# A change to a kernel

A Trainium2 kernel in raw Bass. Each change is traced through the code before it is run; then its result is given, and at the end why.

## The inputs

From the reference program:

~~~python
kernel_name = 'mk_dlrm_tower_d1_rec_r8_f79c23'
~~~

The reference program's inputs, by name, type and shape:

~~~text
r_dense_features: float32 [2048, 128]
ids: int32 [2048, 26]
tbl_0: float32 [1000, 128]
tbl_1: float32 [12500, 128]
tbl_2: float32 [1000, 128]
tbl_3: float32 [125000, 128]
tbl_4: float32 [1250, 128]
tbl_5: float32 [1000, 128]
tbl_6: float32 [12500, 128]
tbl_7: float32 [12500, 128]
tbl_8: float32 [1000, 128]
tbl_9: float32 [1250, 128]
tbl_10: float32 [1250, 128]
tbl_11: float32 [1000, 128]
tbl_12: float32 [1000, 128]
tbl_13: float32 [1250, 128]
tbl_14: float32 [12500, 128]
tbl_15: float32 [1000, 128]
tbl_16: float32 [12500, 128]
tbl_17: float32 [1000, 128]
tbl_18: float32 [12500, 128]
tbl_19: float32 [12500, 128]
tbl_20: float32 [1000, 128]
tbl_21: float32 [1000, 128]
tbl_22: float32 [1250, 128]
tbl_23: float32 [1000, 128]
tbl_24: float32 [1250, 128]
tbl_25: float32 [1000, 128]
W_top1: float32 [607, 512]
b_top1: float32 [512]
W_top2: float32 [512, 256]
b_top2: float32 [256]
W_top3: float32 [256, 1]
~~~

## The kernel

This version passes the check below. Lines that stand in the diff are not repeated here, as marked.

~~~python
import numpy as np
import concourse.bass as bass
# ... lines 3 to 27 stand in the diff
        pairs += [(r, s) for r in range(r0, r0 + BAND) for s in range(r0 + BAND - 1, SIDE)]
    pairs.append((SIDE - 1, SIDE - 1))
    for i in range(BAND - 1):
        pairs += [(r0 + i, s) for r0 in range(0, SIDE - 1, BAND) for s in range(r0 + i, r0 + BAND - 1)]
    return pairs
def pair_rows():
    rows = []
    for r, s in pair_list():
        a, b = sorted((ORDER[r], ORDER[s + 1]))
        rows.append(DIM + a * FEATURES - a * (a + 1) // 2 + (b - a - 1))
    assert len(set(rows)) == PAIRS
    return rows
def dlrm_tower(nc, dense, ids_gathered, ids_looked_up, tables, w1_dense, w1_pairs, b1, w2, b2, w3, out):
    fp32, fp32r = mybir.dt.float32, mybir.dt.float32r
    i32, i16, u32 = mybir.dt.int32, mybir.dt.int16, mybir.dt.uint32
    ALU, ACT = mybir.AluOpType, mybir.ActivationFunctionType
# ... lines 44 to 187 stand in the diff
        zeroed, const_ready = sem("zeroed"), sem("const_ready")
        hot_used = sem("hot_used")
        embeds_done = sem("embeds_done")
# ... lines 191 to 199 stand in the diff
        h2_ready = sem("h2_ready")
        y_ready = sem("y_ready")
        w_high = sem("w_high")
        stage_zeroed, w1_sum = sem("stage_zeroed"), sem("w1_sum")
        mix_zeroed = sem("mix_zeroed")
        table_low = sem("table_low")
        hot_ready = sem("hot_ready")
        turn_done = sem("turn_done")
        dense_low = sem("dense_low")
        z_low = sem("z_low")
        h1_low = sem("h1_low")
        w_low = sem("w_low")
        block = ctx.enter_context(nc.Block())
        def wait(engine, semaphore, count):
            if count > 0:
                engine.wait_ge(semaphore, count)
        def run(parts):
# ... lines 217 to 275 stand in the diff
                    .then_inc(lids_in[k % LIDS], 16)
            def drow(t):
                use = GROUP_NO[t, len(GROUP[t]) - 1]
                wait(sp, embeds_done, use - ROW_SLOTS + 1)
                sp.dma_start(rows[:, use % ROW_SLOTS, len(GROUP[t][-1]) - 1, :], dense[t * TILE:(t + 1) * TILE, :]) \
                    .then_inc(dense_in[t % 2], 16)
            def weights_load():
                sp.dma_start(w1_stage[:, 0, :], w1_pairs[0:128, :]).then_inc(weights_in, 16)
                sp.dma_start(w1_stage[:, 1, :], w1_pairs[128:256, :]).then_inc(weights_in, 16)
                sp.wait_ge(stage_zeroed, 1)
                sp.dma_start(w1_stage[0:KCH[2], 2, :], w1_pairs[256:PAIRS, :]).then_inc(weights_in, 16)
                sp.dma_start(w1_stage[:, 3, :], w1_dense[0:DIM, :]).then_inc(weights_in, 16)
                sp.dma_start(w1_stage[:, 4, :], w1_dense[DIM:2 * DIM, :]).then_inc(weights_in, 16)
                sp.dma_start(w2_stage[:, :, :], w2.rearrange("(c p) n -> p c n", p=128)).then_inc(weights_in, 16)
                sp.dma_start(w3_sb[:, :], w3).then_inc(weights_in, 16)
                sp.dma_start(b1_sb[:, :], b1).then_inc(weights_in, 16)
                sp.dma_start(b2_sb[:, :], b2).then_inc(weights_in, 16)
            sp.dma_start(gather_ids[:, 0, :], ids_gathered[:, 0, :]).then_inc(first_ids_in, 16)
            run({"load": load, "lids": load_lids, "drow": drow, "weights_load": weights_load})
        @block.gpsimd
        def _(pool):
            pool.memset(ident[:, :], 0.0).then_inc(zeroed, 1)
            pool.iota(row_number_i[:, :], pattern=[[1, CHUNKS]], base=0, channel_multiplier=CHUNKS) \
                .then_inc(zeroed, 1)
            pool.wait_ge(zeroed, 2)
# ... lines 301 to 312 stand in the diff
                    for q, f in enumerate(group):
                        if f < FEATURES - 1:
                            g = f - FEWEST
                            pool.indirect_dma_start(
                                out=rows[:, use % ROW_SLOTS, q, :], out_offset=None, in_=tables[GATHERED[g]],
                                in_offset=bass.IndirectOffsetOnAxis(ap=gather_ids[:, t, g:g + 1], axis=0),
                            ).then_inc(rows_in[use % ROW_SLOTS], 16)
        def rows_landed(use):
            return 16 * sum(len([f for f in GROUP[t][e] if f < FEATURES - 1])
                            for t, e in GROUP_USES[use % ROW_SLOTS:use + 1:ROW_SLOTS])
# ... lines 323 to 347 stand in the diff
                pe.wait_ge(rows_in[n % ROW_SLOTS], rows_landed(n))
                if e == len(GROUP[t]) - 1:
                    pe.wait_ge(dense_in[t % 2], 16 * (t // 2 + 1))
                wait_emb_bank(pe, use)
# ... lines 352 to 397 stand in the diff
                    pe.matmul(bank, w1l[0:k, c, cols], high, start=False, stop=False)
                    last = pe.matmul(bank, w1h[0:k, c, cols], low, start=False, stop=(c == 2))
# ... lines 400 to 492 stand in the diff
            def z(u, c):
# ... lines 494 to 510 stand in the diff
                act.wait_ge(mlp_full, mlp_use[use] + 1)
# ... lines 512 to 520 stand in the diff
                    act.wait_ge(w1_sum, 1)
                if j < 4:
                    act.activation(w1h[:, j, :], w1_stage[:, j, :], ACT.Copy).then_inc(w_high, 1)
# ... lines 524 to 545 stand in the diff
            def embed(t, e):
                if e < len(GROUP[t]) - 1:
                    return
                use, n = ("embed", t, e), len(GROUP[t][e])
                dve.wait_ge(emb_placed, placed[use])
# ... lines 551 to 567 stand in the diff
                    dve.wait_ge(weights_in, 16 * 9)
                    dve.tensor_tensor(w1_stage[:, 3, :], w1_stage[:, 3, :], w1_stage[:, 4, :], ALU.add) \
                        .then_inc(w1_sum, 1)
                dve.wait_ge(w_high, j + 1)
                if j < 4:
                    dve.tensor_tensor(w1l[:, j, :], w1_stage[:, j, :], w1h[:, j, :].bitcast(fp32), ALU.subtract) \
                        .then_inc(w_low, 1)
                else:
                    half = slice(2 * (j - 4), 2 * (j - 4) + 2)
                    dve.tensor_tensor(w2l[:, half, :], w2_stage[:, half, :], w2h[:, half, :].bitcast(fp32),
                                      ALU.subtract).then_inc(w_low, 1)
            dve.memset(w1_stage[:, 2, :], 0.0).then_inc(stage_zeroed, 1)
# ... lines 580 to 586 stand in the diff
    ids = np.asarray(inputs["ids"])
    w1 = np.asarray(inputs["W_top1"])
    low_ids = np.ascontiguousarray(ids[:, LOOKED_UP].T).view(np.int16)[:, 0::2]
    arrays = {
        "dense": np.ascontiguousarray(inputs["r_dense_features"]),
        "ids_gathered": np.ascontiguousarray(ids[:, GATHERED].reshape(-1, 128, len(GATHERED)).transpose(1, 0, 2)),
        "ids_looked_up": np.ascontiguousarray(low_ids),
        "w1_dense": np.ascontiguousarray(np.concatenate([w1[:DIM], w1[DIM + PAIRS:]])),
        "w1_pairs": np.ascontiguousarray(w1[pair_rows()]),
        "b1": np.ascontiguousarray(np.asarray(inputs["b_top1"]).reshape(-1, 128).T),
        "w2": np.ascontiguousarray(inputs["W_top2"]),
        "b2": np.ascontiguousarray(np.asarray(inputs["b_top2"]).reshape(-1, 128).T),
        "w3": np.ascontiguousarray(np.asarray(inputs["W_top3"]).reshape(-1, 128).T),
    }
    for t in range(TABLES):
# ... lines 602 to 608 stand in the diff
    dlrm_tower(nc, ap["dense"], ap["ids_gathered"], ap["ids_looked_up"],
               [ap[f"table{t}"] for t in range(TABLES)], ap["w1_dense"], ap["w1_pairs"],
               ap["b1"], ap["w2"], ap["b2"], ap["w3"], out)
    return run_bass_kernel_spmd(nc, [arrays], core_ids=[0]).results[0]["y"]
~~~

## The check

Each version is built for the chip and then run in the instruction-level simulator with its race detector on. The run must end, and the outputs must be finite and agree with the reference within bounds. A version can fail by a data race, a semaphore race, a deadlock, NaN or inf, wrong values, a read of memory that it has not written, or a refusal by the build. The simulator fills memory that was never written with NaN and refuses most reads of bytes that still belong to an earlier tile.

## Change 1, to the kernel above

~~~diff
--- before.py
+++ after.py
@@ -3,25 +3,19 @@
 from concourse import mybir
 from contextlib import ExitStack
 BATCH, DIM, TABLES = 2048, 128, 26
-AT = {"high": 0.1, "low": 0.0, "wload": -0.626, "hots": 0.001, "g0": 0.053, "g1": 0.352, "gs": 0.159,
-      "gb": 0.083, "turn": 0.06, "pairs": 0.072, "w0": 0.108, "ws": 0.049, "z0": 0.854, "uz0": 0.574,
-      "uz1": 0.9, "l1o": 0.111, "l1s": 0.03, "l2o": 0.289, "l2s": 0.059, "l3o": 0.05, "ul1o": 0.125,
-      "ul1s": 0.045, "ul2o": 0.074, "ul2s": 0.086, "ul3o": 0.173, "look": 0.026, "em": -0.398, "em1": -0.035,
-      "es": 0.341, "e0": -0.333, "e1": 0.074, "e2": 0.653, "e3": 1.083, "ug0": 0.009, "ug1": 0.358,
-      "z6": 0.862, "em14": 0.034, "em15": -0.06, "upairs": 0.127}
 VOCAB = [1000, 12500, 1000, 125000, 1250, 1000, 12500, 12500, 1000, 1250, 1250, 1000, 1000, 1250,
          12500, 1000, 12500, 1000, 12500, 12500, 1000, 1000, 1250, 1000, 1250, 1000]
 FEATURES = TABLES + 1
 PAIRS = FEATURES * (FEATURES - 1) // 2
 HIDDEN1, HIDDEN2 = 512, 256
-BLOCK_LOOKUPS = [10] * 6 + [11] * 2
+BLOCK_LOOKUPS = [11] * 4
 LOOKUPS, FEWEST = max(BLOCK_LOOKUPS), min(BLOCK_LOOKUPS)
 LOOKED_UP = [t for t in range(TABLES) if VOCAB[t] == 1000][:LOOKUPS]
 ORDER = [t + 1 for t in LOOKED_UP] + [t + 1 for t in range(TABLES) if t not in LOOKED_UP] + [0]
 GATHERED = [f - 1 for f in ORDER[FEWEST:-1]]
 SIDE = FEATURES - 1
 BAND = 5
-BLOCK = 256
+BLOCK = 512
 def pair_list():
     pairs = []
     for r0 in range(0, SIDE - 1, BAND):
@@ -44,144 +38,152 @@
     TILE = 128
     TILES = BATCH // TILE
     BLOCKS = BATCH // BLOCK
-    UNITS = [(t, 2) for t in range(0, TILES - 2, 2)] + [(TILES - 2, 1), (TILES - 1, 1)]
-    UNIT_OF = {t + i: u for u, (t, n) in enumerate(UNITS) for i in range(n)}
+    IN_BLOCK = BLOCK // TILE
+    UNITS = [(t, 2) for t in range(0, TILES, 2)]
     def grouped(features):
         n = -(-len(features) // 4)
         return [features[len(features) * e // n:len(features) * (e + 1) // n] for e in range(n)]
-    GROUP = [grouped(list(range(BLOCK_LOOKUPS[t * TILE // BLOCK], FEATURES))) for t in range(TILES)]
+    GROUP = [grouped(list(range(BLOCK_LOOKUPS[t // IN_BLOCK], FEATURES))) for t in range(TILES)]
     GROUP_USES = [(t, e) for t in range(TILES) for e in range(len(GROUP[t]))]
     GROUP_NO = {use: n for n, use in enumerate(GROUP_USES)}
-    ROW_SLOTS = 7
+    ROW_SLOTS = 5
     WARM_UP = 22
     CHUNKS = 8
     HALF = 16
-    BURSTS = 2
     KCH = [128, 128, PAIRS - 256, DIM]
     N1, N2 = HIDDEN1 // 128, HIDDEN2 // 128
-    HOTS = 8
-    RAW, LIDS = 6, 4
+    HOTS = 6
+    LIDS = 2
     LOOKS = [(b, i) for b in range(BLOCKS) for i in range(BLOCK_LOOKUPS[b])]
-    ACT_CHUNKS = (3, 7)
     timed = []
     def at(time, *step):
         timed.append((time, len(timed), step))
+    FIRST, LENGTH, GROUP_TIME = 90.0, 84.0, 5.0
+    def begins(b):
+        return 3.0 if b == 0 else 3.0 + FIRST + LENGTH * (b - 1)
+    def ends(b):
+        return begins(b) + (FIRST if b == 0 else LENGTH)
     def look_time(k, h):
         b, i = LOOKS[k]
-        return b - 1 + (i + h / 2) / BLOCK_LOOKUPS[b] + (AT["look"] if b else 0.0)
+        if b == 0:
+            return 9.0 + 4.5 * (i + h / 2)
+        return begins(b) + 0.6 + 6.4 * (i + h / 2)
     def embed_time(t, e):
-        return ((AT["e0"], AT["e1"], AT["e2"], AT["e3"])[t] if t < 4 else t / 2 + AT["em"]) + AT["es"] * e / len(GROUP[t]) + (AT["em1"] if t % 2 else 0.0) + (
-            AT["em14"] if t == TILES - 2 else AT["em15"] if t == TILES - 1 else 0.0)
+        g = GROUP_NO[t, e] - GROUP_NO[t // IN_BLOCK * IN_BLOCK, 0]
+        return begins(t // IN_BLOCK) + GROUP_TIME * (g + 1) + 2.9
     for i in range(LOOKUPS):
-        at(-1.6 + 0.1 * i if i >= RAW else -2.0 + i / 100, "load", i)
-        at(-1.1 + 0.1 * i - AT["high"] if i >= 2 else -1.5 + i / 100, "high", i)
-        at(-1.1 + 0.1 * i + AT["low"] if i >= 2 else -1.35 + 0.05 * i, "low", i)
-    at(AT["wload"], "weights_load")
+        at(-20 + i, "load", i)
+        at(-8 + 0.1 * i if i < 2 else look_time(i - 2, 1) - 0.1, "high", i)
+        at(-7 + 0.1 * i if i < 2 else look_time(i - 2, 1) + 0.1, "low", i)
+    at(-5, "weights_load")
     for k in range(len(LOOKS)):
-        at(look_time(k - LIDS, 1) + 0.002 if k >= LIDS else -2.005 + k / 100, "lids", k)
+        at(look_time(k - LIDS, 1) + 2.0 if k >= LIDS else -30 + k, "lids", k)
+        at(look_time(k - 1, 1) + 0.02 if k else -6.5, "hots", k, 0)
+        at(look_time(k, 0) + 0.02 if k else -6.4, "hots", k, 1)
         for h in range(2):
-            at(look_time(k - 1, h) + AT["hots"] if k >= 1 else -1.4 + h / 50, "hots", k, h)
             at(look_time(k, h), "look", k, h)
+        at(look_time(k, 1) + 0.01, "look_out", k)
     for t in range(TILES):
         for e in range(len(GROUP[t])):
             at(embed_time(t, e), "embed", t, e)
         before = GROUP_NO[t, len(GROUP[t]) - 1] - ROW_SLOTS
-        at(embed_time(*GROUP_USES[before]) + 0.001 if before >= 0 else -1.9, "drow", t)
-        begin = t // 2 + (AT["g1"] if t % 2 else AT["g0"])
-        if t >= TILES - 2:
-            begin = t // 2 + (AT["ug1"] if t % 2 else AT["ug0"])
-        for n in (2 * t, 2 * t + 1):
-            for h in range(BURSTS):
-                at(begin + AT["gs"] * (n % 2) + AT["gb"] * h, "gram", n, h)
-            at(begin + AT["gs"] * (n % 2) + AT["gb"] * (BURSTS - 1), "gram_out", n)
-        at(begin + AT["gs"] + AT["gb"] * (BURSTS - 1) + AT["turn"], "turn", t)
-        at(begin + AT["gs"] + AT["gb"] * (BURSTS - 1) + AT["turn"] + AT["pairs" if t < TILES - 1 else "upairs"], "pairs", t)
+        at(embed_time(*GROUP_USES[before]) + 0.1 if before >= 0 else -3, "drow", t)
+    for b in range(BLOCKS):
+        first = b * IN_BLOCK
+        last_rows = embed_time(first + IN_BLOCK - 1, len(GROUP[first]) - 1)
+        at(last_rows - 4.6, "gram", first)
+        at(last_rows - 2.8, "gram", first + 1)
+        at(last_rows - 0.4, "gram", first + 2)
+        at(last_rows + 0.4, "gram", first + 3)
+        at(last_rows - 2.7, "turn", first)
+        at(last_rows - 0.3, "turn", first + 1)
+        at(last_rows + 1.1, "turn", first + 2)
+        at(last_rows + 1.2, "turn", first + 3)
+        at(last_rows + 1.15, "pairs", first)
+        at(last_rows + 1.25, "pairs", first + 1)
+        after = ends(b)
+        at(after + 2.0, "pairs", first + 2)
+        at(after + 2.1, "pairs", first + 3)
+        u = first // 2
+        if b < BLOCKS - 1:
+            plan = [(0.3, 5.0, 2.5, 19.0, 3.0, 27.0), (29.0, 33.0, 3.0, 47.0, 3.0, 55.0)]
+        else:
+            plan = [(0.3, 2.5, 1.5, 9.2, 1.5, 13.0), (8.8, 12.2, 1.5, 18.5, 1.5, 22.0)]
+        for v, (z_at, l1_at, l1_step, l2_at, l2_step, l3_at) in enumerate(plan):
+            for c in range(2):
+                at(after + z_at + 0.1 * c, "z", u + v, c)
+            for n in range(N1):
+                at(after + l1_at + l1_step * n, "l1", u + v, n)
+            for n in range(N2):
+                at(after + l2_at + l2_step * n, "l2", u + v, n)
+            at(after + l3_at, "l3", u + v)
     for j in range(6):
-        at(AT["w0"] + AT["ws"] * j, "weights", j)
-    for u, (t, count) in enumerate(UNITS):
-        if count == 2:
-            begin, x = t // 2 + (AT["z0"] if t < TILES - 4 else AT["z6"]), ""
-        else:
-            begin, x = t // 2 + (AT["uz1"] if t % 2 else AT["uz0"]), "u"
-        for c in range(2):
-            at(begin + 0.02 * c, "z", u, c)
-            at(begin + 0.02 * c, "z_out", u, c)
-        for n in range(N1):
-            at(begin + AT[x + "l1o"] + AT[x + "l1s"] * n, "l1", u, n)
-            at(begin + AT[x + "l1o"] + AT[x + "l1s"] * n, "h1_out", u, n)
-        begin += AT[x + "l1o"] + AT[x + "l1s"] * 3
-        for n in range(N2):
-            at(begin + AT[x + "l2o"] + AT[x + "l2s"] * n, "l2", u, n)
-        at(begin + AT[x + "l3o"] + AT[x + "l2o"] + AT[x + "l2s"], "l3", u)
+        at(58 + 2 * j, "weights", j)
     STEPS = [step for _, _, step in sorted(timed)]
-    def pair_of_looks(k):
-        first = k - LOOKS[k][1] % 2
-        return first, min(first + 1, k - LOOKS[k][1] + len([1 for b, _ in LOOKS if b == LOOKS[k][0]]) - 1)
+    STEP_NO = {step: i for i, step in enumerate(STEPS)}
     emb_bank_of, emb_before = {}, {}
-    last_step = [None] * 3
-    through = [-3, -2, -1]
+    last_step, through = [None] * 3, [-3, -2, -1]
     for now, s in enumerate(STEPS):
-        if s[0] == "embed" or (s[0] == "look" and s[2] == 0 and pair_of_looks(s[1])[0] == s[1]):
+        if s[0] == "embed" or (s[0] == "look" and s[2] == 0):
             i = through.index(min(through))
-            assert through[i] < now
             emb_bank_of[s], emb_before[s] = i, last_step[i]
-            last_step[i] = s if s[0] == "embed" else ("look", pair_of_looks(s[1])[1], 1)
-            through[i] = STEPS.index(last_step[i])
+            last_step[i] = s
+            through[i] = now if s[0] == "embed" else STEP_NO["look_out", s[1]]
+    placed = {s: i + 1 for i, s in enumerate(s for s in STEPS if s[0] in ("embed", "look_out"))}
     mlp_uses = [s for s in STEPS if s[0] in ("z", "l1", "l2", "l3")]
     mlp_use = {s: i for i, s in enumerate(mlp_uses)}
-    placed = {s: i + 1 for i, s in enumerate(s for s in STEPS if s[0] == "embed" or (
-        s[0] == "look" and s[2] == 1 and pair_of_looks(s[1])[1] == s[1]))}
-    over_raw = [s for s in placed if s[1] >= (BLOCK_LOOKUPS[0] if s[0] == "look" else 2)][0]
+    for u in range(2, len(UNITS)):
+        for t in (2 * u, 2 * u + 1):
+            assert STEP_NO["l1", u - 2, N1 - 1] < STEP_NO["embed", t, len(GROUP[t]) - 1]
     ctx = ExitStack()
     with ctx:
         def sb(name, shape, dt=fp32):
             return ctx.enter_context(nc.sbuf_tensor(name, shape, dt))
         def sem(name):
             return ctx.enter_context(nc.semaphore(name))
-        def banks(name, n):
-            return [ctx.enter_context(nc.psum_tensor(f"{name}{i}", [128, 512], fp32)) for i in range(n)]
+        def banks(name, n, width=1):
+            return [ctx.enter_context(nc.psum_tensor(f"{name}{i}", [128, 512 * width], fp32)) for i in range(n)]
         ident = sb("ident", [128, 128])
-        emb_at = nc.sbuf_base
-        emb = sb("emb", [128, 2 * BLOCK, FEATURES])
-        raw = nc.alloc_sbuf_tensor_at("raw", [128, RAW, CHUNKS * DIM], fp32, offset=emb_at + BLOCK * FEATURES * 4)
+        emb = sb("emb", [128, BLOCK, FEATURES])
+        UNIT = 2 * TILE
         room_at = nc.sbuf_base
-        room = sb("room", [128, 2 * (N1 + 3) * BLOCK])
-        h1h = nc.alloc_sbuf_tensor_at("h1h", [128, N1, BLOCK], fp32r, offset=room_at)
-        h1l = nc.alloc_sbuf_tensor_at("h1l", [128, N1, BLOCK], fp32r, offset=room_at + N1 * BLOCK * 4)
-        zh_at = room_at + 2 * N1 * BLOCK * 4
-        zh = nc.alloc_sbuf_tensor_at("zh", [128, 3, BLOCK], fp32r, offset=zh_at)
-        zl = nc.alloc_sbuf_tensor_at("zl", [128, 3, BLOCK], fp32r, offset=zh_at + 3 * BLOCK * 4)
-        h2 = nc.alloc_sbuf_tensor_at("h2", [128, N2, BLOCK], fp32, offset=zh_at)
+        room = sb("room", [128, 2 * (N1 + 3) * UNIT])
+        h1h = nc.alloc_sbuf_tensor_at("h1h", [128, N1, UNIT], fp32r, offset=room_at)
+        h1l = nc.alloc_sbuf_tensor_at("h1l", [128, N1, UNIT], fp32r, offset=room_at + N1 * UNIT * 4)
+        zh_at = room_at + 2 * N1 * UNIT * 4
+        zh = nc.alloc_sbuf_tensor_at("zh", [128, 3, UNIT], fp32r, offset=zh_at)
+        zl = nc.alloc_sbuf_tensor_at("zl", [128, 3, UNIT], fp32r, offset=zh_at + 3 * UNIT * 4)
+        h2 = sb("h2", [128, N2, UNIT])
         w1_stage = nc.alloc_sbuf_tensor_at("w1_stage", [128, 5, HIDDEN1], fp32, offset=room_at)
         w2_stage = nc.alloc_sbuf_tensor_at("w2_stage", [128, N1, HIDDEN2], fp32, offset=room_at + 5 * HIDDEN1 * 4)
+        table_at = nc.sbuf_base
+        table_hl = sb("table_hl", [128, LOOKUPS, 2, CHUNKS * DIM], fp32r)
+        raw = nc.alloc_sbuf_tensor_at("raw", [128, LOOKUPS, 2, CHUNKS * DIM], fp32, offset=table_at)
         rows = sb("rows", [128, ROW_SLOTS, 4, DIM])
-        table_hl = sb("table_hl", [128, LOOKUPS, 2, CHUNKS * DIM], fp32r)
         hot = sb("hot", [128, HOTS, BLOCK], fp32r)
         lids = sb("lids", [128, LIDS, BLOCK], i16)
-        dense_h = sb("dense_h", [128, 2, BLOCK], fp32r)
-        dense_l = sb("dense_l", [128, 2, BLOCK], fp32r)
+        dense_h = sb("dense_h", [128, 2, UNIT], fp32r)
+        dense_l = sb("dense_l", [128, 2, UNIT], fp32r)
         w1h = sb("w1h", [128, 4, HIDDEN1], fp32r)
         w1l = sb("w1l", [128, 4, HIDDEN1], fp32r)
         w2h = sb("w2h", [128, N1, HIDDEN2], fp32r)
         w2l = sb("w2l", [128, N1, HIDDEN2], fp32r)
         pairs = sb("pairs", [128, 2, PAIRS])
-        gram_sb = sb("gram_sb", [128, SIDE, 32])
-        turned = sb("turned", [128, SIDE, 32])
+        turned = sb("turned", [128, 2, SIDE, 32])
         gather_ids = sb("gather_ids", [128, TILES, len(GATHERED)], i32)
         w3_sb = sb("w3_sb", [128, N2])
         b1_sb = sb("b1_sb", [128, N1])
         b2_sb = sb("b2_sb", [128, N2])
         row_number = sb("row_number", [128, CHUNKS])
         row_number_i = sb("row_number_i", [128, CHUNKS], i32)
-        minus_row = sb("minus_row", [128, CHUNKS])
         y_rows = sb("y_rows", [128, TILE])
         emb_ps = banks("emb_ps", 3)
-        mix_ps = banks("mix_ps", 2)
-        mlp_ps = banks("mlp_ps", 3)
+        mix_ps = banks("mix_ps", 2, width=2)
+        mlp_ps = banks("mlp_ps", 1)
         first_ids_in, ids_in = sem("first_ids_in"), sem("ids_in")
         rows_in = [sem(f"rows_in{s}") for s in range(ROW_SLOTS)]
         dense_in = [sem(f"dense_in{s}") for s in range(2)]
-        raw_in = [sem(f"raw_in{s}") for s in range(RAW)]
+        raw_in = [sem(f"raw_in{i}") for i in range(LOOKUPS)]
         lids_in = [sem(f"lids_in{s}") for s in range(LIDS)]
         weights_in = sem("weights_in")
         y_out = sem("y_out")
@@ -191,9 +193,7 @@
         grams_done = sem("grams_done")
         mlp_full = sem("mlp_full")
         table_high = sem("table_high")
-        apart, hot_by_act = sem("apart"), sem("hot_by_act")
         emb_placed = sem("emb_placed")
-        gram_out = sem("gram_out")
         pairs_done = sem("pairs_done")
         z_high = sem("z_high")
         h1_high = sem("h1_high")
@@ -217,59 +217,55 @@
             for what, *n in STEPS:
                 if what in parts:
                     parts[what](*n)
-        def by_scalar(n):
-            return CHUNKS <= n < CHUNKS * BLOCK_LOOKUPS[0] and n % CHUNKS in ACT_CHUNKS
-        def hots_by(scalar, n):
-            return sum(by_scalar(m) == scalar for m in range(n))
         def emb_bank(use):
             return emb_ps[emb_bank_of[use]]
         def mlp_bank(use):
-            return mlp_ps[mlp_use[use] % 3]
+            i = mlp_use[use] % 3
+            return mlp_ps[0] if i == 0 else mix_ps[1][:, 512 * (i - 1):512 * i]
         def wait_emb_bank(engine, use):
             before = emb_before[use]
             if before is not None:
                 what, n, e = before
-                if what == "embed" and e == len(GROUP[n]) - 1:
+                if what == "look":
+                    engine.wait_ge(emb_placed, placed["look_out", n])
+                elif e == len(GROUP[n]) - 1:
                     engine.wait_ge(dense_low, n + 1)
                 else:
                     engine.wait_ge(emb_placed, placed[before])
+        def wait_mlp_use(engine, n):
+            what, u, *n = mlp_uses[n]
+            if what == "z":
+                engine.wait_ge(z_low, 2 * u + n[0] + 1)
+            elif what == "l1":
+                engine.wait_ge(h1_low, N1 * u + n[0] + 1)
+            elif what == "l2":
+                engine.wait_ge(h2_ready, N2 * u + n[0] + 1)
+            else:
+                engine.wait_ge(y_ready, u + 1)
+        def turned_before(step):
+            return max([t + 1 for t in range(1, TILES, 2) if STEP_NO["gram", t] < STEP_NO[step]], default=0)
         def wait_mlp_bank(engine, use):
             if mlp_use[use] >= 3:
-                what, u, *n = mlp_uses[mlp_use[use] - 3]
-                if what == "z":
-                    engine.wait_ge(z_low, 2 * u + n[0] + 1)
-                elif what == "l1":
-                    engine.wait_ge(h1_low, N1 * u + n[0] + 1)
-                elif what == "l2":
-                    engine.wait_ge(h2_ready, N2 * u + n[0] + 1)
-                else:
-                    engine.wait_ge(y_ready, u + 1)
+                wait_mlp_use(engine, mlp_use[use] - 3)
+            if mlp_use[use] % 3:
+                wait(engine, turn_done, turned_before(use))
         def samples(t):
-            return slice(t % 4 * TILE, t % 4 * TILE + TILE)
+            return slice(t % IN_BLOCK * TILE, t % IN_BLOCK * TILE + TILE)
         def dense_part(dense_x, t):
             return dense_x[:, t // 2 % 2, t % 2 * TILE:t % 2 * TILE + TILE]
-        def wide(u):
-            return TILE * UNITS[u][1]
-        def own(u):
-            t, count = UNITS[u]
-            return slice(t % 2 * TILE, t % 2 * TILE + TILE * count)
-        def dense_of(dense_x, u):
-            return dense_x[:, UNITS[u][0] // 2 % 2, own(u)]
-        def z_part(z_x, bank, u, c):
+        def z_part(z_x, bank, c):
             if c == 0:
-                return z_x[:, 0:2, own(u)], bank[:, :].rearrange("p (c s) -> p c s", c=2)[:, :, 0:wide(u)]
-            return z_x[0:KCH[2], 2, own(u)], bank[0:KCH[2], 0:wide(u)]
+                return z_x[:, 0:2, :], bank[:, :].rearrange("p (c s) -> p c s", c=2)
+            return z_x[0:KCH[2], 2, :], bank[0:KCH[2], 0:UNIT]
         @block.sync
         def _(sp):
             def load(i):
-                wait(sp, table_low, i - RAW + 1)
-                sp.dma_start(raw[:, i % RAW, :], tables[LOOKED_UP[i]].rearrange("(p c) d -> p (c d)", c=CHUNKS)) \
-                    .then_inc(raw_in[i % RAW], 16)
+                sp.dma_start(raw[:, i, 1, :], tables[LOOKED_UP[i]].rearrange("(p c) d -> p (c d)", c=CHUNKS)) \
+                    .then_inc(raw_in[i], 16)
                 if i == 2:
                     sp.dma_start(gather_ids[:, 1:TILES, :], ids_gathered[:, 1:TILES, :]).then_inc(ids_in, 16)
             def load_lids(k):
-                wait(sp, hot_ready, hots_by(False, CHUNKS * (k - LIDS + 1)))
-                wait(sp, hot_by_act, hots_by(True, CHUNKS * (k - LIDS + 1)))
+                wait(sp, hot_ready, CHUNKS * (k - LIDS + 1))
                 b, i = LOOKS[k]
                 sp.dma_start(lids[:, k % LIDS, :],
                              ids_looked_up[i:i + 1, b * BLOCK:(b + 1) * BLOCK].to_broadcast([128, BLOCK])) \
@@ -301,12 +297,12 @@
             pool.affine_select(out=ident[:, :], in_=ident[:, :], compare_op=ALU.not_equal, fill=1.0,
                                base=0, pattern=[[-1, 128]], channel_multiplier=1).then_inc(const_ready, 1)
             pool.tensor_copy(row_number[:, :], row_number_i[:, :]).then_inc(const_ready, 1)
-            pool.wait_ge(const_ready, 2)
-            pool.tensor_scalar(minus_row[:, :], row_number[:, :], -1.0, None, ALU.mult).then_inc(const_ready, 1)
             pool.wait_ge(first_ids_in, 16)
             for t in range(TILES):
                 if t == 1:
                     pool.wait_ge(ids_in, 16)
+                if t % IN_BLOCK == 0:
+                    wait(pool, grams_done, t)
                 for e, group in enumerate(GROUP[t]):
                     use = GROUP_NO[t, e]
                     wait(pool, embeds_done, use - ROW_SLOTS + 1)
@@ -323,25 +319,18 @@
         @block.tensor
         def _(pe):
             def look(k, h):
-                first, _ = pair_of_looks(k)
-                use, i = ("look", first, 0), LOOKS[k][1]
-                bank = emb_bank(use)[:, BLOCK * (k - first):BLOCK * (k - first) + BLOCK]
+                use, i = ("look", k, 0), LOOKS[k][1]
+                bank = emb_bank(use)
                 if h == 0:
-                    if k == first:
-                        wait_emb_bank(pe, use)
-                    if k < BLOCK_LOOKUPS[0]:
+                    wait_emb_bank(pe, use)
+                    if k < LOOKUPS:
                         pe.wait_ge(table_low, k + 1)
-                    elif k == BLOCK_LOOKUPS[0]:
-                        pe.wait_ge(table_low, LOOKUPS)
                 for c in range(h * CHUNKS // 2, (h + 1) * CHUNKS // 2):
                     n = k * CHUNKS + c
-                    if by_scalar(n):
-                        pe.wait_ge(hot_by_act, hots_by(True, n + 1))
-                    else:
-                        pe.wait_ge(hot_ready, hots_by(False, n + 1))
+                    pe.wait_ge(hot_ready, n + 1)
                     cols = slice(DIM * c, DIM * c + DIM)
-                    pe.matmul(bank, table_hl[:, i, 0, cols], hot[:, n % HOTS, :], start=(c == 0), stop=False)
-                    pe.matmul(bank, table_hl[:, i, 1, cols], hot[:, n % HOTS, :],
+                    pe.matmul(bank[:, :], table_hl[:, i, 0, cols], hot[:, n % HOTS, :], start=(c == 0), stop=False)
+                    pe.matmul(bank[:, :], table_hl[:, i, 1, cols], hot[:, n % HOTS, :],
                               start=False, stop=(c == CHUNKS - 1)).then_inc(hot_used, 1)
             def embed(t, e):
                 use, n = ("embed", t, e), GROUP_NO[t, e]
@@ -352,46 +341,49 @@
                 for q in range(len(GROUP[t][e])):
                     last = pe.transpose(emb_bank(use)[:, 128 * q:128 * q + 128], rows[:, n % ROW_SLOTS, q, :], ident[:, :])
                 last.then_inc(embeds_done, 1)
-            def gram(n, h):
-                t, side = n // 2, n % 2
-                bank = mix_ps[n % 2]
-                if h == 0 and side == 0:
-                    b = t // 2
-                    pe.wait_ge(emb_placed, max(
-                        [placed["look", pair_of_looks(k)[1], 1] for k in range(len(LOOKS)) if LOOKS[k][0] == b] +
-                        [placed["embed", t, e] for e in range(len(GROUP[t]))]))
-                if h == 0:
-                    wait(pe, gram_out, n - 1)
-                for q in range(h * HALF // BURSTS, (h + 1) * HALF // BURSTS):
-                    for j in range(4):
-                        s = t % 4 * TILE + 32 * j + HALF * side + q
-                        last = pe.matmul(bank[32 * j:32 * j + SIDE, SIDE * q:SIDE * q + SIDE],
-                                         emb[:, s, 1:FEATURES], emb[:, s, 0:SIDE], start=True, stop=True)
-                if h == BURSTS - 1:
-                    last.then_inc(grams_done, 1)
+            def gram(t):
+                b = t // IN_BLOCK
+                pe.wait_ge(emb_placed, max(
+                    [placed["look_out", k] for k in range(len(LOOKS)) if LOOKS[k][0] == b] +
+                    [placed["embed", t, e] for e in range(len(GROUP[t]))]))
+                wait(pe, turn_done, t - 1)
+                if t % 2:
+                    for n in range(mlp_count_before("gram", t))[-3:]:
+                        if n % 3:
+                            wait_mlp_use(pe, n)
+                for side in range(2):
+                    for q in range(HALF):
+                        for j in range(4):
+                            s = t % IN_BLOCK * TILE + 32 * j + HALF * side + q
+                            col = 512 * side + SIDE * q
+                            last = pe.matmul(mix_ps[t % 2][32 * j:32 * j + SIDE, col:col + SIDE],
+                                             emb[:, s, 1:FEATURES], emb[:, s, 0:SIDE], start=True, stop=True)
+                last.then_inc(grams_done, 1)
+            def mlp_count_before(*step):
+                return len([s for s in mlp_uses if STEP_NO[s] < STEP_NO[step]])
             def z(u, c):
                 use = ("z", u, c)
                 if c == 0:
-                    pe.wait_ge(pairs_done, sum(UNITS[u]))
+                    pe.wait_ge(pairs_done, 2 * u + 2)
                 wait_mlp_bank(pe, use)
                 for d in ((0, 1), (2,))[c]:
-                    for t in range(UNITS[u][1]):
-                        at_col = BLOCK * (d % 2) + TILE * t
+                    for t in range(2):
+                        at_col = UNIT * (d % 2) + TILE * t
                         last = pe.transpose(mlp_bank(use)[0:KCH[d], at_col:at_col + TILE],
-                                            pairs[:, (UNITS[u][0] + t) % 2, 128 * d:128 * d + KCH[d]], ident[:, :])
+                                            pairs[:, t, 128 * d:128 * d + KCH[d]], ident[:, :])
                 last.then_inc(mlp_full, 1)
             def l1(u, n):
                 use = ("l1", u, n)
-                bank, cols = mlp_bank(use)[:, 0:wide(u)], slice(128 * n, 128 * n + 128)
+                bank, cols = mlp_bank(use)[:, 0:UNIT], slice(128 * n, 128 * n + 128)
                 if u == 0 and n == 0:
                     pe.wait_ge(w_low, 6)
                 wait_mlp_bank(pe, use)
                 for c in (3, 0, 1, 2):
                     if c == 3:
-                        high, low = dense_of(dense_h, u), dense_of(dense_l, u)
-                        pe.wait_ge(dense_low, sum(UNITS[u]))
+                        high, low = dense_h[:, u % 2, :], dense_l[:, u % 2, :]
+                        pe.wait_ge(dense_low, 2 * u + 2)
                     else:
-                        high, low = zh[0:KCH[c], c, own(u)], zl[0:KCH[c], c, own(u)]
+                        high, low = zh[0:KCH[c], c, :], zl[0:KCH[c], c, :]
                         pe.wait_ge(z_low, 2 * u + c // 2 + 1)
                     k = KCH[c]
                     pe.matmul(bank, w1h[0:k, c, cols], high, start=(c == 3), stop=False)
@@ -400,93 +392,63 @@
                 last.then_inc(mlp_full, 1)
             def l2(u, n):
                 use = ("l2", u, n)
-                bank, cols = mlp_bank(use)[:, 0:wide(u)], slice(128 * n, 128 * n + 128)
+                bank, cols = mlp_bank(use)[:, 0:UNIT], slice(128 * n, 128 * n + 128)
                 wait_mlp_bank(pe, use)
                 for c in range(N1):
                     pe.wait_ge(h1_low, N1 * u + c + 1)
-                    pe.matmul(bank, w2h[:, c, cols], h1h[:, c, own(u)], start=(c == 0), stop=False)
-                    pe.matmul(bank, w2l[:, c, cols], h1h[:, c, own(u)], start=False, stop=False)
-                    last = pe.matmul(bank, w2h[:, c, cols], h1l[:, c, own(u)], start=False, stop=(c == N1 - 1))
+                    pe.matmul(bank, w2h[:, c, cols], h1h[:, c, :], start=(c == 0), stop=False)
+                    pe.matmul(bank, w2l[:, c, cols], h1h[:, c, :], start=False, stop=False)
+                    last = pe.matmul(bank, w2h[:, c, cols], h1l[:, c, :], start=False, stop=(c == N1 - 1))
                 last.then_inc(mlp_full, 1)
             def l3(u):
                 use = ("l3", u)
                 wait_mlp_bank(pe, use)
                 pe.wait_ge(h2_ready, N2 * (u + 1))
                 for c in range(N2):
-                    for t in range(UNITS[u][1]):
+                    for t in range(2):
                         last = pe.matmul(mlp_bank(use)[32 * t:32 * t + 1, 0:TILE], w3_sb[:, c:c + 1],
-                                         h2[:, c, own(u)][:, TILE * t:TILE * t + TILE], start=(c == 0), stop=(c == N2 - 1))
+                                         h2[:, c, TILE * t:TILE * t + TILE], start=(c == 0), stop=(c == N2 - 1))
                 last.then_inc(mlp_full, 1)
             pe.wait_ge(const_ready, 2)
             pe.wait_ge(mix_zeroed, 2)
             for _ in range(WARM_UP):
-                pe.matmul(mlp_ps[2][:, 0:128], ident[:, :], ident[:, :], start=True, stop=True)
+                pe.matmul(mlp_ps[0][:, 0:128], ident[:, :], ident[:, :], start=True, stop=True)
             run({"look": look, "embed": embed, "gram": gram, "z": z, "l1": l1, "l2": l2, "l3": l3})
         @block.scalar
         def _(act):
             def high(i):
-                act.wait_ge(raw_in[i % RAW], 16 * (i // RAW + 1))
-                act.activation(table_hl[:, i, 0, :], raw[:, i % RAW, :], ACT.Copy).then_inc(table_high, 1)
-            def hots(k, h):
-                for c in range(h * CHUNKS // 2, (h + 1) * CHUNKS // 2):
-                    n = k * CHUNKS + c
-                    if not by_scalar(n):
-                        continue
-                    made = hots_by(True, n)
-                    act.wait_ge(lids_in[k % LIDS], 16 * (k // LIDS + 1))
-                    wait(act, hot_used, n - HOTS + 1)
-                    if made == 0:
-                        act.wait_ge(const_ready, 3)
-                    act.activation(hot[:, n % HOTS, :], lids[:, k % LIDS, :], ACT.Abs,
-                                   bias=minus_row[:, c:c + 1]).then_inc(apart, 1)
-                    act.wait_ge(apart, made + 1)
-                    act.activation(hot[:, n % HOTS, :], hot[:, n % HOTS, :].bitcast(fp32), ACT.Relu, scale=-1.0, bias=1.0) \
-                        .then_inc(hot_by_act, 1)
-            def place(step, to, bank):
-                if step == over_raw:
-                    act.wait_ge(table_low, LOOKUPS)
-                act.activation(to, bank, ACT.Copy).then_inc(emb_placed, 1)
-            def look(k, h):
-                first, last = pair_of_looks(k)
-                if h == 0 or k < last:
-                    return
-                n, i, half = last - first + 1, LOOKS[first][1], LOOKS[k][0] % 2 * BLOCK
+                act.wait_ge(raw_in[i], 16)
+                act.activation(table_hl[:, i, 0, :], raw[:, i, 1, :], ACT.Copy).then_inc(table_high, 1)
+            def look_out(k):
+                b, i = LOOKS[k]
                 act.wait_ge(hot_used, CHUNKS * (k + 1))
-                place(("look", k, 1), emb[:, half:half + BLOCK, i:i + n],
-                      emb_bank(("look", first, 0))[:, 0:BLOCK * n].rearrange("p (k s) -> p s k", k=n))
+                act.activation(emb[:, :, i], emb_bank(("look", k, 0))[:, :], ACT.Copy).then_inc(emb_placed, 1)
             def embed(t, e):
                 use = ("embed", t, e)
                 bank, n, first = emb_bank(use), len(GROUP[t][e]), GROUP[t][e][0]
                 act.wait_ge(embeds_done, GROUP_NO[t, e] + 1)
                 if e == len(GROUP[t]) - 1:
                     act.activation(dense_part(dense_h, t), bank[:, 128 * n - 128:128 * n], ACT.Copy)
-                place(use, emb[:, samples(t), first:first + n],
-                      bank[:, 0:128 * n].rearrange("p (k s) -> p s k", k=n))
-            def gram(n):
-                t, side = n // 2, n % 2
-                act.wait_ge(grams_done, n + 1)
-                if side == 0:
-                    wait(act, turn_done, t)
-                act.activation(gram_sb[:, :, HALF * side:HALF * side + HALF].rearrange("p r q -> p q r"),
-                               mix_ps[n % 2][:, 0:SIDE * HALF].rearrange("p (q r) -> p q r", r=SIDE), ACT.Copy) \
-                    .then_inc(gram_out, 1)
+                act.activation(emb[:, samples(t), first:first + n],
+                               bank[:, 0:128 * n].rearrange("p (k s) -> p s k", k=n), ACT.Copy).then_inc(emb_placed, 1)
             def pair_copies(t):
                 act.wait_ge(turn_done, t + 1)
                 if t >= 2:
-                    act.wait_ge(mlp_full, mlp_use["z", UNIT_OF[t - 2], 1] + 1)
-                col = 0
+                    act.wait_ge(mlp_full, mlp_use["z", t // 2 - 1, 1] + 1)
+                slot, col = t % 2, 0
                 for r0 in range(0, SIDE - 1, BAND):
                     wide = SIDE - (r0 + BAND - 1)
-                    act.activation(pairs[:, t % 2, col:col + BAND * wide].rearrange("p (r s) -> p r s", r=BAND),
-                                   turned[:, r0:r0 + BAND, r0 + BAND - 1:SIDE], ACT.Copy)
+                    act.activation(pairs[:, slot, col:col + BAND * wide].rearrange("p (r s) -> p r s", r=BAND),
+                                   turned[:, slot, r0:r0 + BAND, r0 + BAND - 1:SIDE], ACT.Copy)
                     col += BAND * wide
-                act.activation(pairs[:, t % 2, col:col + 1], turned[:, SIDE - 1, SIDE - 1:SIDE], ACT.Copy)
+                act.activation(pairs[:, slot, col:col + 1], turned[:, slot, SIDE - 1, SIDE - 1:SIDE], ACT.Copy)
                 col += 1
                 for i in range(BAND - 1):
                     wide = BAND - 1 - i
                     last = act.activation(
-                        pairs[:, t % 2, col:col + BAND * wide].rearrange("p (k s) -> p k s", k=BAND),
-                        bass.AP(turned, 33 * i, [[SIDE * 32, 128], [33 * BAND, BAND], [1, wide]]), ACT.Copy)
+                        pairs[:, slot, col:col + BAND * wide].rearrange("p (k s) -> p k s", k=BAND),
+                        bass.AP(turned, slot * SIDE * 32 + 33 * i, [[2 * SIDE * 32, 128], [33 * BAND, BAND], [1, wide]]),
+                        ACT.Copy)
                     col += BAND * wide
                 assert col == PAIRS
                 last.then_inc(pairs_done, 1)
@@ -494,17 +456,17 @@
                 act.wait_ge(mlp_full, mlp_use["z", u, c] + 1)
                 if u == 0 and c == 0:
                     act.wait_ge(w_low, 6)
-                high, bank = z_part(zh, mlp_bank(("z", u, c)), u, c)
+                high, bank = z_part(zh, mlp_bank(("z", u, c)), c)
                 act.activation(high, bank, ACT.Copy).then_inc(z_high, 1)
             def l1(u, n):
-                bank = mlp_bank(("l1", u, n))[:, 0:wide(u)]
+                bank = mlp_bank(("l1", u, n))[:, 0:UNIT]
                 act.wait_ge(mlp_full, mlp_use["l1", u, n] + 1)
-                act.activation(h1h[:, n, own(u)], bank, ACT.Relu, bias=b1_sb[:, n:n + 1])
+                act.activation(h1h[:, n, :], bank, ACT.Relu, bias=b1_sb[:, n:n + 1])
                 act.activation(bank, bank, ACT.Relu, bias=b1_sb[:, n:n + 1]).then_inc(h1_high, 1)
             def l2(u, n):
                 use = ("l2", u, n)
                 act.wait_ge(mlp_full, mlp_use[use] + 1)
-                act.activation(h2[:, n, own(u)], mlp_bank(use)[:, 0:wide(u)], ACT.Relu,
+                act.activation(h2[:, n, :], mlp_bank(use)[:, 0:UNIT], ACT.Relu,
                                bias=b2_sb[:, n:n + 1]).then_inc(h2_ready, 1)
             def l3(u):
                 use = ("l3", u)
@@ -512,9 +474,8 @@
                 wait(act, y_out, 16 * u)
                 act.activation(y_rows[:, :], mlp_bank(use)[:, 0:TILE], ACT.Copy).then_inc(y_ready, 1)
                 act.wait_ge(y_ready, u + 1)
-                first, count = UNITS[u]
-                act.dma_start(out[first * TILE:(first + count) * TILE, :].rearrange("(t s) o -> t (s o)", t=count),
-                              y_rows[0:32 * count:32, :]).then_inc(y_out, 16)
+                act.dma_start(out[2 * u * TILE:(2 * u + 2) * TILE, :].rearrange("(t s) o -> t (s o)", t=2),
+                              y_rows[0:64:32, :]).then_inc(y_out, 16)
             def weights(j):
                 act.wait_ge(weights_in, 16 * 9)
                 if j == 3:
@@ -524,22 +485,20 @@
                 else:
                     half = slice(2 * (j - 4), 2 * (j - 4) + 2)
                     act.activation(w2h[:, half, :], w2_stage[:, half, :], ACT.Copy).then_inc(w_high, 1)
-            run({"high": high, "hots": hots, "look": look, "embed": embed, "gram_out": gram, "pairs": pair_copies, "z_out": z,
-                 "h1_out": l1, "l2": l2, "l3": l3, "weights": weights})
+            run({"high": high, "look_out": look_out, "embed": embed, "pairs": pair_copies, "z": z,
+                 "l1": l1, "l2": l2, "l3": l3, "weights": weights})
             act.wait_ge(y_out, 16 * len(UNITS))
         @block.vector
         def _(dve):
             def low(i):
                 dve.wait_ge(table_high, i + 1)
-                dve.tensor_tensor(table_hl[:, i, 1, :], raw[:, i % RAW, :], table_hl[:, i, 0, :].bitcast(fp32),
+                dve.tensor_tensor(table_hl[:, i, 1, :], raw[:, i, 1, :], table_hl[:, i, 0, :].bitcast(fp32),
                                   ALU.subtract).then_inc(table_low, 1)
             def hots(k, h):
                 if h == 0:
                     dve.wait_ge(lids_in[k % LIDS], 16 * (k // LIDS + 1))
                 for c in range(h * CHUNKS // 2, (h + 1) * CHUNKS // 2):
                     n = k * CHUNKS + c
-                    if by_scalar(n):
-                        continue
                     wait(dve, hot_used, n - HOTS + 1)
                     dve.tensor_scalar(hot[:, n % HOTS, :], lids[:, k % LIDS, :],
                                       row_number[:, c:c + 1], None, ALU.is_equal).then_inc(hot_ready, 1)
@@ -551,17 +510,19 @@
                 dve.tensor_tensor(dense_part(dense_l, t), emb_bank(use)[:, 128 * n - 128:128 * n],
                                   dense_part(dense_h, t).bitcast(fp32), ALU.subtract).then_inc(dense_low, 1)
             def turn(t):
-                dve.wait_ge(gram_out, 2 * t + 2)
-                wait(dve, pairs_done, t)
-                dve.transpose(turned[:, :, :].bitcast(u32), gram_sb[:, :, :].bitcast(u32)).then_inc(turn_done, 1)
+                dve.wait_ge(grams_done, t + 1)
+                wait(dve, pairs_done, t - 1)
+                grams = mix_ps[t % 2][:, :].rearrange("p (h x) -> p h x", h=2)[:, :, 0:SIDE * HALF]
+                dve.transpose(turned[:, t % 2, :, :].rearrange("p r (h q) -> p r h q", h=2).bitcast(u32),
+                              grams.rearrange("p h (q r) -> p r h q", r=SIDE).bitcast(u32)).then_inc(turn_done, 1)
             def z(u, c):
                 dve.wait_ge(z_high, 2 * u + c + 1)
-                low, bank = z_part(zl, mlp_bank(("z", u, c)), u, c)
-                dve.tensor_tensor(low, bank, z_part(zh, mlp_bank(("z", u, c)), u, c)[0].bitcast(fp32), ALU.subtract) \
+                low, bank = z_part(zl, mlp_bank(("z", u, c)), c)
+                dve.tensor_tensor(low, bank, z_part(zh, mlp_bank(("z", u, c)), c)[0].bitcast(fp32), ALU.subtract) \
                     .then_inc(z_low, 1)
             def l1(u, n):
                 dve.wait_ge(h1_high, N1 * u + n + 1)
-                dve.tensor_tensor(h1l[:, n, own(u)], mlp_bank(("l1", u, n))[:, 0:wide(u)], h1h[:, n, own(u)].bitcast(fp32),
+                dve.tensor_tensor(h1l[:, n, :], mlp_bank(("l1", u, n))[:, 0:UNIT], h1h[:, n, :].bitcast(fp32),
                                   ALU.subtract).then_inc(h1_low, 1)
             def weights(j):
                 if j == 0:
@@ -580,7 +541,7 @@
             for bank in mix_ps:
                 dve.memset(bank[:, :], 0.0).then_inc(mix_zeroed, 1)
             dve.wait_ge(const_ready, 2)
-            run({"low": low, "hots": hots, "embed": embed, "turn": turn, "z_out": z, "h1_out": l1, "weights": weights})
+            run({"low": low, "hots": hots, "embed": embed, "turn": turn, "z": z, "l1": l1, "weights": weights})
 def kernel(**inputs):
     import concourse.bacc as bacc
     from concourse.bass_utils import run_bass_kernel_spmd
@@ -602,7 +563,7 @@
         table = np.asarray(inputs[f"tbl_{t}"])
         fill = 1024 - VOCAB[t] if t in LOOKED_UP else 0
         arrays[f"table{t}"] = np.ascontiguousarray(np.pad(table, ((0, fill), (0, 0))))
-    nc = bacc.Bacc("TRN2", target_bir_lowering=False, num_devices=1, dynamic_dma_scratch_size=4096)
+    nc = bacc.Bacc("TRN2", target_bir_lowering=False, num_devices=1, dynamic_dma_scratch_size=2048)
     ap = {name: nc.dram_tensor(name, a.shape, mybir.dt.from_np(a.dtype), kind="ExternalInput").ap()
           for name, a in arrays.items()}
     out = nc.dram_tensor("y", (BATCH, 1), mybir.dt.float32, kind="ExternalOutput").ap()
~~~

### Trace

1. Hunks in order.
 - `AT` goes. `BLOCK_LOOKUPS = [11] * 4` and `BLOCK` becomes 512.
 - The schedule is rewritten in absolute times; all units are two tiles; `ROW_SLOTS` 5, `HOTS` 6, `LIDS` 2.
 - `emb` holds one block. `h2` has its own bytes. `raw` lies over `table_hl`. `turned` has two slots. `gram_sb` and `minus_row` go.
 - PSUM: `mix_ps` is two tensors of two banks, `mlp_ps` is one bank, and MLP uses borrow `mix_ps[1]`.
 - Semaphores `apart`, `hot_by_act` and `gram_out` go. Pool gains a `grams_done` wait. `const_ready` ends at 2.
 - PE, ACT and DVE bodies follow; the DVE transpose reads PSUM. DMA scratch drops to 2048.

2. SBUF bytes per partition: ident 512, emb 55296, room 14336, h2 2048, table_hl 90112, rows 10240, hot 12288, lids 2048, dense pair 4096, w1 pair 16384, w2 pair 8192, pairs 2808, turned 6656, gather_ids 16*15*4 = 960, small ones 608. The sum is 226584. The limit is a little under 229376 - 2048 = 227328, so about 600 remain. Rounding `w3_sb`, `b1_sb`, `b2_sb` and `pairs` up to 32 bytes costs 72. It fits. The same sum for the passing code is 224632 of a little under 225280. PSUM: 3 + 4 + 1 = 8 banks.

3. Aliases. `w1_stage` (10240) and `w2_stage` (4096) fill `room` exactly. ACT's first z waits `w_low, 6`, and PE l1 waits the same, so staging is finished before `zh` or `h1h` is written. `raw[:, i, 1, :]` is exactly `table_hl[:, i, 1, :]`: `high` reads it into half 0, then `low` waits `table_high, i + 1` and subtracts in place at identical addresses, fp32, with one element read before its own write. Each `raw_in[i]` has one DMA and one wait of 16.

4. Does anything still need the third `const_ready`? Only `minus_row` used it; PE and DVE wait for 2, which `affine_select` and `tensor_copy` supply.

5. One-hots. hots(0,1) at -6.4 makes n = 4..7; n = 7 waits `hot_used` 2. PE look(0,0) is its first step, needing `table_low` 1 (low(0) at -7, earlier on DVE) and hot_ready 1, 2: available. Middle, k = 5: hots(5,0), n = 43 waits `hot_used` 38, columns 0..37, inside look(4,1), whose own one-hots came in hots(4,1). Last, k = 43: n = 351 waits 346, inside look(43,0), needing `hot_ready` up to 348 from hots(43,0). No cycle. `lids` k waits `hot_ready, 8*(k-1)`, so block k-2's reads are finished, and its step precedes hots(k,0). low(k) at look_time(k-2,1)+0.1 precedes look(k,0).

6. Embedding banks. At most one look is open, because look_out is 0.01 after look(k,1). With three banks `min(through)` never picks the open one, so the removed assertion would hold. Release of a look bank is `placed["look_out", n]`; release of a dense group is `dense_low`, behind DVE's `emb_placed` wait. `placed` is in ACT's order.

7. Single `emb`: can look_out of block 1 overwrite data still read by gram(3)? look_out waits only `hot_used, CHUNKS * (k + 1)`. gram(3) is at 3+82.9+0.4 = 86.3, look(11,0) at 93.6. The Trainium skill's TensorE page says matmuls start and complete in program order, so that increment follows gram(3). Later blocks: gram at begins+83.3, look at begins+84.6. Embeds come later still. Closed by PE order.

8. Rows. Use 19 (tile 4, last) sits in slot 4; drow(4) waits `embeds_done` 15, past use 14. drow(t+2) waits 4t+7, beyond tile t's last embed 4t+4, so `dense_in` never mixes two DMAs. Pool's `grams_done, t` at t = 4 needs four grams, none of which needs a block-1 gather.

9. Turn and pairs, block 1 offsets from begins: turn(4) 80.2, turn(5) 82.6, turn(6) 84.0, pairs(4) 84.05, turn(7) 84.1, pairs(5) 84.15, z(2,0) 84.3. turn(6) waits `pairs_done` 5, a step that sorts later. Cycle? pairs(4) on ACT needs turn_done 5 and old z(1,1); ACT's earlier steps end at embed(7,3), 82.9, which needs nothing from DVE past 84.0. No cycle. turn(7) waits 6; pairs(5) needs turn_done 6 from turn(5). Good. pairs(6) at after+2.0 waits z(2,1), after+0.4. The two `turned` slots are protected by `wait(dve, pairs_done, t - 1)`. In the sliced AP, row pitch 2*26*32 and slot offset 832 match.

10. Shared `mix_ps[1]`. An MLP use with remainder 1 or 2 waits use-3 and `turned_before(use)`. z(0,1) waits turn_done 4: turn(3) was read out. gram(t) odd waits the last three earlier uses not divisible by 3, which are the latest of each bank; for t = 1 the range is empty. gram(5) at 173.1 follows l3(1) at 148. Even grams touch only `mix_ps[0]`, with turn_done t-1 releasing it. gram(7) waits turn_done 6, turn(5) being DVE step 82.6 before it. `mix_zeroed` covers all four banks, so unwritten rows 26..31 and l3's full-partition read are finite; `mlp_ps[0]` gets columns 0..127 in the warm-up.

11. MLP buffers in the tight last block: l1(6) last at 7.0, z(7) 8.8, l2(6) 9.2 and 10.7, l1(7) 12.2, l3(6) 13.0, l2(7) 18.5. ACT writes `zh`, `h1h`, `h2` after the matching `mlp_full`, which follows the earlier reads in PE order. `mlp_use` numbers the interleaving and ACT uses the same order. `dense_h` reuse: l1(0,3) at 105.5 precedes embed(4,3) at 115.9; l1(1,3) at 135 precedes embed(6,3) at 155.9.

12. DVE transpose operand: source dims r 26, h 2, q 16 (element steps 1, 512, 26), three free dims, 32-bit, one PSUM input. Stream order r,(h,q) gives 32-column blocks with sample 16h+q, matching `s`. The read spans two banks; the Trainium skill states that trn2 may read several PSUM banks with one instruction. The DMA scratch of 2048: the skill gives no minimum for it; one gather moves 128 rows.

13. Weighing: no fault on any schedule was found. The riskiest access is ACT's `emb[:, :, i]` write over the single `emb`, closed by `act.wait_ge(hot_used, CHUNKS * (k + 1))` with PE order; next the borrowed banks, closed by `turned_before`. Left open are the builder's view of the four-dimensional transpose and the smaller scratch. The forecast is a pass.

Verdict before the run: it passes the check (chance of passing: 87 in 100).

### Result

The version passed the check. It also gave the right result on a Trainium2 chip.

## Why change 1 passed

A near version failed with a data race:

~~~text
RaceCondition: Single-core race (core 0)
WRITE(h2_53) without proper synchronization with prior op READ(zh_51) which is DVE instruction #448, but this WRITE is only synchronized with DVE instructions through #447.
Prior Instruction I-7206 : DVE TensorTensor wait:S[z_high]>=15 out=[dt.float32r@zl_52_set:[[768, 128], [1, 512]]] in=[dt.float32@mlp_ps0_set:[[512, 128], [1, 512]], dt.float32@zh_51_set:[[768, 128], [1, 512]]] op=AluOpType.subtract  update:S[z_low]++1
[cut]
~~~

From that version to this one:

~~~diff
--- before.py
+++ after.py
@@ -146,7 +146,7 @@
         ident = sb("ident", [128, 128])
         emb = sb("emb", [128, BLOCK, FEATURES])
+        UNIT = 2 * TILE
         room_at = nc.sbuf_base
-        room = sb("room", [128, 2 * (N1 + 3) * 2 * TILE])
-        UNIT = 2 * TILE
+        room = sb("room", [128, 2 * (N1 + 3) * UNIT])
         h1h = nc.alloc_sbuf_tensor_at("h1h", [128, N1, UNIT], fp32r, offset=room_at)
         h1l = nc.alloc_sbuf_tensor_at("h1l", [128, N1, UNIT], fp32r, offset=room_at + N1 * UNIT * 4)
@@ -154,5 +154,5 @@
         zh = nc.alloc_sbuf_tensor_at("zh", [128, 3, UNIT], fp32r, offset=zh_at)
         zl = nc.alloc_sbuf_tensor_at("zl", [128, 3, UNIT], fp32r, offset=zh_at + 3 * UNIT * 4)
-        h2 = nc.alloc_sbuf_tensor_at("h2", [128, N2, UNIT], fp32, offset=zh_at)
+        h2 = sb("h2", [128, N2, UNIT])
         w1_stage = nc.alloc_sbuf_tensor_at("w1_stage", [128, 5, HIDDEN1], fp32, offset=room_at)
         w2_stage = nc.alloc_sbuf_tensor_at("w2_stage", [128, N1, HIDDEN2], fp32, offset=room_at + 5 * HIDDEN1 * 4)
@@ -564,5 +564,5 @@
         fill = 1024 - VOCAB[t] if t in LOOKED_UP else 0
         arrays[f"table{t}"] = np.ascontiguousarray(np.pad(table, ((0, fill), (0, 0))))
-    nc = bacc.Bacc("TRN2", target_bir_lowering=False, num_devices=1, dynamic_dma_scratch_size=4096)
+    nc = bacc.Bacc("TRN2", target_bir_lowering=False, num_devices=1, dynamic_dma_scratch_size=2048)
     ap = {name: nc.dram_tensor(name, a.shape, mybir.dt.from_np(a.dtype), kind="ExternalInput").ap()
           for name, a in arrays.items()}
~~~

`h2 = sb("h2", [128, N2, UNIT])` keeps it right. The new last-block plan puts z(7,0) at 8.8, before l2(6,0) at 9.2, so unit 7's `zh` is live while unit 6's `h2` is written.

In the near version `h2` started at `zh_at`: its 2048 bytes are exactly `zh[:, 0:2]`, what z(7,0) fills. The message's `z_high>=15` is 2*7+0+1, the DVE subtract of z(7,0). The writer is likely ACT's l2(6,0). Three MLP uses before it is l1(6,3), so its chain reaches DVE no later than `h1_low`, #447; z(7,0) is the next DVE instruction, #448. By the code, l1(7) at 12.2 would also have read overwritten `zh` (not run).

The kernel before change 1 had the same alias. There wide units ran l3(u-1) before z(u), and the two last units used disjoint columns through `own(u)`.

The extra 2048 bytes make 226584; with a 4096 scratch only a little under 225280 are free, with 2048, a little under 227328. The deciding rule, that a write must be ordered after earlier reads of its bytes, comes from the message.

The trace in hindsight. The forecast was right. Step 1 notes that `h2` has its own bytes and step 11 gives the decisive order, z(7) 8.8 before l2(6) 9.2, but neither says that this order needs the separate tensor. Step 11 argues from PE order, which alone would not order ACT's `h2` write after DVE's read of `zh`. Step 13 named `emb[:, :, i]` and the borrowed banks as riskiest, so the real risk was only partly closed. Step 2's 226584, 227328 and 224632 recount correctly. The result settles step 12's and 13's doubts: the build took the PSUM transpose and the 2048 scratch, and the chip gave the right result.

To carry over. When a change reorders pipeline stages of neighbouring units, list the tensors laid over each other by explicit offset. For each, check that, where the two units use the same bytes, the next unit's write of one is not scheduled before the last unit's write of the other, and that a wait covers every engine's reads.
